# Two-layer block: routed experts with rotary attention, then a selective state-space mixer

A Trainium2 kernel in raw Bass, and a series of changes to it. Each change is traced through the code, then its result is given.

`layer_kernel` runs three blocks in turn: `route_block` assigns tokens to expert slots, `attend_block` computes attention and the expert layers, and `mix_block` runs the state-space layer with a quantised projection. In `attend_block` the engines loop over eight sequences, and each sequence also carries two experts. Queries and keys are split into three bf16 parts, stored to DRAM through `parts`, and stacked into 96 rows of `q_st` and `k_st`, so that one matmul sums six part products. A first score pass, `scores`, serves the row maxima; these are placed in three more rows of `q_st`, and `scores_t` recomputes the transposed scores for the exponential. The engines and the DMAs that SP issues are ordered by explicit semaphores with counts that accumulate over the sequences, and the eight banks of `ps` are shared by all stages.

## The inputs

The reference program's inputs, by name, type and shape:

~~~text
L0_attn_x: float32 [8, 512, 256]
L0_attn_Wq: float32 [256, 256]
L0_attn_Wk: float32 [256, 256]
L0_attn_Wv: float32 [256, 256]
L0_ffn_gate_w: float32 [16, 256]
L0_ffn_w1: float32 [16, 256, 1024]
L0_ffn_w2: float32 [16, 1024, 256]
L1_attn_in_proj_w: float32 [1024, 256]
L1_attn_conv1d_w: float32 [512, 4]
L1_attn_conv1d_b: float32 [512]
L1_attn_x_proj_w: float32 [48, 512]
L1_attn_dt_proj_w: float32 [512, 16]
L1_attn_dt_proj_b: float32 [512]
L1_attn_A_log: float32 [512, 16]
L1_attn_D_param: float32 [512]
L1_attn_out_proj_w: float32 [256, 512]
L1_ffn_weight: float32 [256, 256]
L1_ffn_bias: float32 [256]
~~~

## The kernel

This version passes the check below. Parts that the changes do not touch are left out, as marked.

~~~python
from contextlib import ExitStack
import concourse.bass as bass
from concourse import mybir
F32 = mybir.dt.float32
BF16 = mybir.dt.bfloat16
I32 = mybir.dt.int32
U32 = mybir.dt.uint32
ALU = mybir.AluOpType
ACT = mybir.ActivationFunctionType
AX = mybir.AxisListType
P = 128
BATCH, SEQ, DM = 8, 512, 256
TT = SEQ // P
NT = BATCH * TT
KD = DM // P
HEADS, HD = 16, 16
GH = 4
GROUPS = HEADS // GH
VW = 32
EXPERTS, HID = 16, 1024
HC = HID // P
CAP = int(1.25 * BATCH * SEQ / EXPERTS)
SLOTS = EXPERTS * CAP
SLOT_TILES = [(0, P), (P, P), (2 * P, CAP - 2 * P)]
DI = 512
DC = DI // P
NS = 16
DTR = 16
TAPS = 4
NG = 4
EPS = 1e-5
SCALE = HD ** -0.5
QB = 32
NBLK = DM // QB
GRID_MAX = 7.5
K_PARTS = [0, 1, 2, 0, 1, 0]
Q_PARTS = [0, 0, 0, 1, 1, 2]
STACK = HD * len(K_PARTS)
MROWS = 3
def route_block(nc, io, sb):
    with ExitStack() as ctx:
        def buf(name, shape, dt=F32):
            return ctx.enter_context(nc.sbuf_tensor(name, shape, dt))
        def sem(name):
            return ctx.enter_context(nc.semaphore(name))
        x_in = buf("x_in", [P, NT, DM])
        stats = buf("stats", [P, TT, 6])
        moments = buf("moments", [P, NT, 2])
        mom_cur = buf("mom_cur", [P, TT, 2])
        rstd = buf("rstd", [P, NT])
        power = buf("power", [P, NT])
        xn_cur = buf("xn_cur1", [P, TT, DM])
        xn_t = buf("xn_t1", [P, KD, SEQ])
        gate_t = buf("gate_t", [P, KD, EXPERTS])
        tri = buf("tri", [P, P])
        ones = buf("ones", [P, P])
        rev = buf("rev", [P, EXPERTS])
        logits = buf("logits", [P, NT, EXPERTS])
        work = buf("work", [P, NT, EXPERTS])
        onehot = buf("onehot", [P, NT, EXPERTS])
        place = buf("place", [P, NT, EXPERTS])
        total = buf("total", [P, NT, EXPERTS])
        zero_nt = buf("zero_nt", [P, NT])
        top = buf("top", [P, NT])
        rank = buf("rank", [P, NT])
        slot = buf("slot", [P, NT])
        keep = buf("keep", [P, NT])
        zeros = buf("zeros", [P, 2560])
        xt_ps = ctx.enter_context(nc.psum_tensor("xt_ps1", [P, KD, SEQ], F32))
        lg_ps = ctx.enter_context(nc.psum_tensor("lg_ps", [P, TT, EXPERTS], F32))
        cum_ps = ctx.enter_context(nc.psum_tensor("cum_ps", [P, NT, EXPERTS], F32))
        tot_ps = ctx.enter_context(nc.psum_tensor("tot_ps", [P, NT, EXPERTS], F32))
# ... lines 73 to 91 left out
        with nc.Block() as block:
# ... lines 93 to 109 left out
            def _(dve):
# ... lines 111 to 137 left out
                wide = [P, NT, EXPERTS]
                top_w = top[:, :].unsqueeze(2).broadcast_to(wide)
                rev_w = rev[:, :].unsqueeze(1).broadcast_to(wide)
                nc.vector.tensor_tensor(work[:, :, :], logits[:, :, :], top_w, ALU.is_equal)
                nc.vector.tensor_tensor(place[:, :, :], logits[:, :, :], top_w, ALU.subtract).then_inc(top_ready, 1)
# ... lines 143 to 146 left out
                dve.drain()
                nc.vector.tensor_tensor(onehot[:, :, :], rev_w, rank[:, :].unsqueeze(2).broadcast_to(wide),
                                        ALU.is_equal).then_inc(onehot_ready, 1)
                dve.wait_ge(exp_ready, 1)
# ... lines 151 to 229 left out
def attend_block(nc, io, sb):
    with ExitStack() as ctx:
        def buf(name, shape, dt=F32):
            return ctx.enter_context(nc.sbuf_tensor(name, shape, dt))
        def sem(name):
            return ctx.enter_context(nc.semaphore(name))
# ... lines 236 to 241 left out
        rope_c = buf("rope_c", [P, 2, SEQ])
        parts = buf("parts", [P, 3, 4, SEQ], BF16)
        q_st = buf("q_st", [P, HEADS, SEQ], BF16)
        k_st = buf("k_st", [P, HEADS, SEQ], BF16)
        v = buf("v", [P, TT, HEADS, VW])
        m = buf("m", [P, 2, TT, GH])
        nil = buf("nil", [P, TT, GH])
        m_rest = buf("m_rest", [P, TT, GH])
        m_parts = buf("m_parts", [P, TT, MROWS, GH], BF16)
        m_row = buf("m_row", [MROWS * GH, SEQ], BF16)
        prob = buf("prob", [P, 5, 2, SEQ])
        o_sb = buf("o_sb", [P, SEQ])
        inv = buf("inv", [P, TT, GH])
        att = buf("att", [P, TT, DM])
        x_res = buf("x_res", [P, TT, DM])
        w1 = buf("w1", [P, 2, KD, HID])
        w2 = buf("w2", [P, 2, HC, DM])
        rows = buf("rows", [P, 2, len(SLOT_TILES), DM])
        rows_t = buf("rows_t", [P, KD, CAP])
        hid = buf("hid", [P, HC, CAP])
        e_out = buf("e_out", [P, 2, len(SLOT_TILES), DM])
        rope_s = e_out[:, :, :, :].rearrange("p i j d -> p (i j d)")[:, 0:2 * SEQ].rearrange("p (u t) -> p u t", t=SEQ)
        ps = ctx.enter_context(nc.psum_tensor("ps2", [P, 8, SEQ], F32))
        const_loaded = sem("const_loaded2")
        set_up = sem("set_up2")
        xn_copied = sem("xn_copied2")
        xt_done = sem("xt_done2")
        xt_copied = sem("xt_copied2")
        qk_done = sem("qk_done")
        rope_done = sem("rope_done")
        parts_ready = sem("parts_ready")
        parts_stored = sem("parts_stored")
        stacked = [sem("stacked_a"), sem("stacked_b")]
        v_done = sem("v_done")
        v_copied = sem("v_copied")
        s_done = sem("s_done")
        s_reduced = sem("s_reduced")
        m_split = sem("m_split")
        m_turned = sem("m_turned")
        m_row_ready = sem("m_row_ready")
        m_stored = sem("m_stored")
        m_placed = sem("m_placed")
        st_done = sem("st_done")
        prob_ready = sem("prob_ready")
        pv_done = sem("pv_done")
        o_copied = sem("o_copied")
        o_turned = sem("o_turned")
        o_scaled = sem("o_scaled")
        x_loaded = sem("x_loaded2")
        x1_ready = sem("x1_ready")
        x1_stored = sem("x1_stored")
        w_loaded = [sem("w_loaded_a"), sem("w_loaded_b")]
        rows_turned = sem("rows_turned")
        rows_copied = sem("rows_copied")
        hid_done = sem("hid_done")
        hid_ready = sem("hid_ready")
        e_done = sem("e_done")
        e_copied = sem("e_copied")
        e_stored = sem("e_stored")
        ST = [0, 2]
        S0 = 4
        PV = 6
        TURN = 7
        V0 = 0
        ROWS = [2, 0]
        HIDE = [0, 2]
        E_OUT = [(4, 5), (6, 3)]
        STEPS = 2 * TT
        ALL = GROUPS * STEPS
        LOOK = 15
        PB = 5
        PVS = ALL // 2
        PROJECT_AT = [21, 22, 24, 25]
        NEXT = 18
        TURN_AT = [(g + 1) * STEPS - LOOK + 2 for g in range(1, GROUPS)]
        TILES = len(SLOT_TILES)
        with nc.Block() as block:
            @block.sync
            def _(sp):
                sp.dma_start(attn_w[:, :, :], io["attn_w"].rearrange("(k p) c -> p k c", p=P)).then_inc(const_loaded, 16)
                sp.dma_start(cos[:, :], io["cos"]).then_inc(const_loaded, 16)
                sp.dma_start(sin[:, :], io["sin"]).then_inc(const_loaded, 16)
                sp.sem_inc(x1_stored, 16)
                def load_expert(i, e):
                    sp.dma_start(w1[:, i, :, :], io["w1"][e].rearrange("(k p) h -> p k h", p=P)).then_inc(w_loaded[i], 16)
                    sp.dma_start(w2[:, i, :, :], io["w2"][e].rearrange("(k p) d -> p k d", p=P)).then_inc(w_loaded[i], 16)
                    for j, (s0, n) in enumerate(SLOT_TILES):
                        sp.dma_start(rows[0:n, i, j, :], io["dispatch"][bass.ds(e * CAP + s0, n), :]).then_inc(w_loaded[i], 16)
                def sequence(b, more):
                    for side in range(2):
                        sp.wait_ge(parts_ready, b * 2 + side + 1)
                        for part in range(3):
                            sp.dma_start(io["parts"][part, 2 * side:2 * side + 2].rearrange("u p t -> p u t"),
                                         parts[:, part, 2 * side:2 * side + 2, :]).then_inc(parts_stored, 16)
                    sp.wait_ge(v_done, b * 2 + 2)
                    sp.wait_ge(parts_stored, b * 96 + 96)
                    for half in range(2):
                        for st, u, order in ((q_st, half, Q_PARTS), (k_st, 2 + half, K_PARTS)):
                            for j, part in enumerate(order):
                                sp.dma_start(st[j * HD:(j + 1) * HD, half * HEADS // 2:(half + 1) * HEADS // 2, :],
                                             io["parts"][part, u].rearrange("(h d) t -> d h t", d=HD)).then_inc(stacked[half], 16)
                    sp.wait_ge(x1_ready, b + 1)
                    sp.wait_ge(x1_stored, b * 16 + 16)
                    sp.dma_start(x_res[:, :, :], io["x"][b].rearrange("(t p) c -> p t c", p=P)).then_inc(x_loaded, 16)
                    for i in range(2):
                        for j, (s0, n) in enumerate(SLOT_TILES):
                            sp.wait_ge(e_copied, (2 * b + i) * TILES + j + 1)
                            sp.dma_start(io["expert_out"][bass.ds((2 * b + i) * CAP + s0, n), :], e_out[0:n, i, j, :]).then_inc(e_stored, 16)
                        sp.wait_ge(e_stored, (2 * b + i + 1) * TILES * 16)
                        if more:
                            load_expert(i, 2 * b + 2 + i)
                        if i == 0:
                            place_maxima(b, 0)
                    for g in range(1, GROUPS):
                        place_maxima(b, g)
                    sp.wait_ge(x1_ready, b + 2)
                    sp.dma_start(io["x1"][b], att[:, :, :]).then_inc(x1_stored, 16)
                def place_maxima(b, g):
                    sp.wait_ge(m_row_ready, b * GROUPS + g + 1)
                    sp.dma_start(io["maxima"], m_row[:, :]).then_inc(m_stored, 16)
                    sp.wait_ge(m_stored, (b * GROUPS + g + 1) * 16)
                    sp.dma_start(q_st[STACK:STACK + MROWS, g * GH:(g + 1) * GH, :],
                                 io["maxima"].rearrange("(r h) t -> r h t", h=GH)).then_inc(m_placed, 16)
                for i in range(2):
                    load_expert(i, i)
                with sp.Fori(0, BATCH - 1) as b:
                    sequence(b, True)
                sequence(BATCH - 1, False)
                sp.wait_ge(x1_stored, BATCH * 16 + 16)
                sp.wait_ge(e_stored, EXPERTS * TILES * 16)
            @block.gpsimd
            def _(pool):
                nc.gpsimd.memset(v[:, :, :, HD:VW], 0.0)
                pool.drain()
                nc.gpsimd.memset(v[:, :, :, HD:HD + 1], 1.0)
                pool.drain()
                nc.gpsimd.memset(k_st[STACK:P, :, :], -1.0)
                pool.drain()
                nc.gpsimd.memset(nil[:, :, :], 0.0)
# ... lines 381 to 383 left out
                nc.gpsimd.memset(sb["pick"][:, :, :], 0.0)
                for part in range(3):
                    pool.drain()
                    nc.gpsimd.affine_select(out=sb["pick"][:, :, :], in_=sb["pick"][:, :, :], compare_op=ALU.not_equal, fill=1.0,
                                            base=-part * 2 * NS, pattern=[[-1, 2 * NS], [0, P]], channel_multiplier=1)
                pool.drain()
                pool.sem_inc(x1_ready, 1)
# ... lines 391 to 410 left out
            def _(act):
                def copy_turned(b):
                    for k in range(KD):
                        act.wait_ge(xt_done, b * KD + k + 1)
                        nc.scalar.activation(xn_t[:, k, :], ps[:, S0 + k, :], ACT.Copy).then_inc(xt_copied, 1)
                copy_turned(0)
                with act.Fori(0, BATCH) as b:
                    for i in range(2):
                        act.wait_ge(v_done, b * 2 + i + 1)
                        nc.scalar.activation(v[:, 2 * i:2 * i + 2, :, 0:HD],
                                             ps[:, V0 + i, :].rearrange("p (t h d) -> p t h d", t=2, d=HD), ACT.Copy).then_inc(v_copied, 1)
                    for i in range(2):
                        for k in range(KD):
                            act.wait_ge(rows_turned, (2 * b + i) * KD + k + 1)
                            nc.scalar.activation(rows_t[:, k, :], ps[:, ROWS[i] + k, 0:CAP], ACT.Copy).then_inc(rows_copied, 1)
                        for h in range(HC):
                            act.wait_ge(hid_done, (2 * b + i) * HC + h + 1)
                            nc.scalar.activation(hid[:, h, :], ps[:, HIDE[i] + h % 2, 0:CAP], ACT.Relu).then_inc(hid_ready, 1)
                    def take_maxima(g):
                        act.wait_ge(m_turned, b * GROUPS + g + 2)
                        if g:
                            act.wait_ge(m_stored, (b * GROUPS + g) * 16)
                        nc.scalar.activation(m_row[:, :], ps[0:MROWS * GH, TURN, :], ACT.Copy).then_inc(m_row_ready, 1)
                    def take_values(g):
                        act.wait_ge(pv_done, b * PVS + (g + 1) * TT)
                        nc.scalar.activation(o_sb[:, :], ps[:, PV, :], ACT.Copy).then_inc(o_copied, 1)
# ... lines 437 to 451 left out
            def _(dve):
                dve.sem_inc(o_scaled, 1)
                dve.wait_ge(const_loaded, 48)
                def rope(b, side):
                    for i in range(2):
                        u = 2 * side + i
                        dve.wait_ge(qk_done, b * 4 + u + 1)
                        nc.vector.tensor_tensor(rope_c[:, i, :], ps[:, S0 + u % 2, :], cos[:, :], ALU.mult)
                        nc.vector.stream_shuffle(rope_s[:, i, :], ps[:, S0 + u % 2, :], [c ^ 1 for c in range(32)]).then_inc(rope_done, 1)
                    dve.drain()
                    nc.vector.tensor_tensor(rope_s[:, :, :], rope_s[:, :, :], sin[:, :].unsqueeze(1).broadcast_to([P, 2, SEQ]), ALU.mult)
                    dve.drain()
                    nc.vector.tensor_tensor(rope_c[:, :, :], rope_c[:, :, :], rope_s[:, :, :], ALU.add)
                    dve.drain()
                    hi, mid, lo = (parts[:, p, 2 * side:2 * side + 2, :] for p in range(3))
                    nc.vector.tensor_copy(hi, rope_c[:, :, :])
                    dve.drain()
# ... lines 469 to 476 left out
                with dve.Fori(0, BATCH) as b:
                    def take_expert(i):
                        for j, (s0, n) in enumerate(SLOT_TILES):
                            if j % 2 == 0:
                                dve.wait_ge(e_done, (2 * b + i) * 2 + j // 2 + 2)
                            nc.vector.tensor_copy(e_out[0:n, i, j, :], ps[0:n, E_OUT[i][j // 2], (j % 2) * DM:(j % 2) * DM + DM]).then_inc(e_copied, 1)
                    def finish(g):
                        dve.wait_ge(o_turned, b * GROUPS + g + 1)
                        o = ps[:, TURN, :].rearrange("p (t h d) -> p t h d", t=TT, d=VW)
                        nc.vector.reciprocal(inv[:, :, :], o[:, :, :, HD])
                        dve.drain()
                        for t in range(TT):
                            r = nc.vector.tensor_tensor(
                                att[:, t, g * GH * HD:(g + 1) * GH * HD].rearrange("p (h d) -> p h d", d=HD),
                                o[:, t, :, 0:HD], inv[:, t, :].unsqueeze(2).broadcast_to([P, GH, HD]), ALU.mult)
                        r.then_inc(o_scaled, 1)
                        dve.drain()
# ... lines 494 to 513 left out
            def _(pe):
# ... lines 515 to 518 left out
                def turn_tokens(b):
                    pe.wait_ge(xn_copied, b + 1)
                    for k in range(KD):
                        for t in range(TT):
                            x = nc.tensor.transpose(ps[:, S0 + k, t * P:(t + 1) * P], xn_cur[:, t, k * P:(k + 1) * P],
                                                    sb["ident"][:, :])
                        x.then_inc(xt_done, 1)
# ... lines 526 to 534 left out
                def values():
                    for t in range(TT):
                        for k in range(KD):
                            x = nc.tensor.matmul(ps[:, V0 + t // 2, (t % 2) * DM:(t % 2) * DM + DM], xn_t[:, k, t * P:(t + 1) * P],
                                                 attn_w[:, k, 2 * DM:3 * DM], start=(k == 0), stop=(k == KD - 1))
                        if t % 2:
                            x.then_inc(v_done, 1)
# ... lines 542 to 545 left out
                with pe.Fori(0, BATCH) as b:
                    def turn_rows(i):
                        pe.wait_ge(w_loaded[i], (b + 1) * 16 * (2 + TILES))
                        for k in range(KD):
                            for j, (s0, n) in enumerate(SLOT_TILES):
                                x = nc.tensor.transpose(ps[:, ROWS[i] + k, s0:s0 + n], rows[0:n, i, j, k * P:(k + 1) * P], sb["ident"][0:n, 0:n])
                            x.then_inc(rows_turned, 1)
                    def hide(i, h):
                        if h == 0:
                            pe.wait_ge(rows_copied, (2 * b + i + 1) * KD)
                        if h >= 2:
                            pe.wait_ge(hid_ready, (2 * b + i) * HC + h - 1)
                        for k in range(KD):
                            x = nc.tensor.matmul(ps[:, HIDE[i] + h % 2, 0:CAP], w1[:, i, k, h * P:(h + 1) * P], rows_t[:, k, :],
                                                 start=(k == 0), stop=(k == KD - 1))
                        x.then_inc(hid_done, 1)
                    def expert_out(i, j, hs):
                        if j == 0 and hs[0] == 0:
                            pe.wait_ge(hid_ready, (2 * b + i + 1) * HC)
                        s0, n = SLOT_TILES[j]
                        for h in hs:
                            x = nc.tensor.matmul(ps[0:n, E_OUT[i][j // 2], (j % 2) * DM:(j % 2) * DM + DM], hid[:, h, s0:s0 + n],
                                                 w2[:, i, h, :], start=(h == 0), stop=(h == HC - 1))
                        if j and h == HC - 1:
                            x.then_inc(e_done, 1)
                    def scores(n, i):
                        g, s = n // STEPS, n % STEPS
                        qt, pair = s // 2, s % 2
                        if n:
                            pe.wait_ge(s_reduced, 2 * (b * ALL + n) + i - 1)
                        if n == ALL // 2 and i == 0:
                            pe.wait_ge(stacked[1], (b + 1) * 16 * 2 * len(K_PARTS))
                        h = g * GH + 2 * pair + i
                        nc.tensor.matmul(ps[:, S0 + i, :], q_st[0:STACK, h, qt * P:(qt + 1) * P], k_st[0:STACK, h, :],
                                         start=True, stop=True).then_inc(s_done, 1)
                    def turn_maxima(g):
                        pe.wait_ge(m_split, b * GROUPS + g + 1)
                        if g == GROUPS - 1:
                            pe.wait_ge(o_scaled, b * GROUPS + 2)
                        for t in range(TT):
                            x = nc.tensor.matmul(ps[0:MROWS * GH, TURN, t * P:(t + 1) * P],
                                                 m_parts[:, t, :, :].rearrange("p r h -> p (r h)"), ident16[:, :],
                                                 start=True, stop=True)
                        x.then_inc(m_turned, 1)
                    def scores_t(n):
                        g, s = n // STEPS, n % STEPS
                        kt, pair = s // 2, s % 2
                        if n >= 2:
                            pe.wait_ge(prob_ready, b * ALL + n - 1)
                        if s == 0:
                            pe.wait_ge(m_placed, (b * GROUPS + g + 1) * 16)
                        for i in range(2):
                            h = g * GH + 2 * pair + i
                            x = nc.tensor.matmul(ps[:, ST[n % 2] + i, :], k_st[0:STACK + MROWS, h, kt * P:(kt + 1) * P],
                                                 q_st[0:STACK + MROWS, h, :], start=True, stop=True)
                        x.then_inc(st_done, 1)
                    def weigh(k):
                        g, kt = k // TT, k % TT
                        pe.wait_ge(prob_ready, b * ALL + 2 * k + 2)
                        if kt == 0 and g:
                            pe.wait_ge(o_copied, b * GROUPS + g)
                        for r in range(GH):
                            x = nc.tensor.matmul(ps[r * VW:(r + 1) * VW, PV, :], v[:, kt, g * GH + r, :],
                                                 prob[:, (2 * k + r // 2) % PB, r % 2, :], start=(kt == 0), stop=(kt == TT - 1))
                        x.then_inc(pv_done, 1)
                    def turn_values(g):
                        pe.wait_ge(o_copied, b * GROUPS + g + 1)
                        pe.wait_ge(m_row_ready, b * GROUPS + min(g + 3, GROUPS))
                        if g:
                            pe.wait_ge(o_scaled, b * GROUPS + g + 1)
                        for t in range(TT):
                            x = nc.tensor.transpose(ps[:, TURN, t * P:(t + 1) * P], o_sb[:, t * P:(t + 1) * P], sb["ident"][:, :])
                        x.then_inc(o_turned, 1)
                    turn_rows(0)
                    pe.wait_ge(v_copied, b * 2 + 2)
                    for h in range(HC):
                        hide(0, h)
                    pe.wait_ge(rope_done, b * 4 + 4)
                    for j in range(TILES):
                        expert_out(0, j, range(HC))
                    pe.wait_ge(stacked[0], (b + 1) * 16 * 2 * len(K_PARTS))
                    pe.wait_ge(e_copied, (2 * b + 1) * TILES)
                    for n in range(LOOK):
                        scores(n, 0)
                        scores(n, 1)
                        if n == 0:
                            turn_rows(1)
                        elif n <= HC:
                            hide(1, n - 1)
                        elif n <= HC + 2 * TILES:
                            j, half = (n - HC - 1) // 2, (n - HC - 1) % 2
                            expert_out(1, j, range(half * HC // 2, (half + 1) * HC // 2))
                        if n == STEPS + 1:
                            turn_maxima(0)
                    for n in range(ALL):
                        if n == 1:
                            pe.wait_ge(e_copied, (2 * b + 2) * TILES)
                        scores_t(n)
                        if n + LOOK < ALL:
                            scores(n + LOOK, 0)
                        if n >= 4 and n % 2 == 0:
                            weigh((n - 4) // 2)
                        g, s = n // STEPS, n % STEPS
                        if g and s == 4:
                            turn_values(g - 1)
                        if n + LOOK < ALL:
                            scores(n + LOOK, 1)
                        if n + 1 in TURN_AT:
                            turn_maxima(TURN_AT.index(n + 1) + 1)
# ... lines 655 to 664 left out
def mix_block(nc, io, sb):
    with ExitStack() as ctx:
        def buf(name, shape, dt=F32):
            return ctx.enter_context(nc.sbuf_tensor(name, shape, dt))
        def sem(name):
            return ctx.enter_context(nc.semaphore(name))
# ... lines 671 to 708 left out
        ps = ctx.enter_context(nc.psum_tensor("ps3", [P, 8, SEQ], F32))
        SPREAD, TURN = 4, 6
# ... lines 711 to 756 left out
        CONSTS = 11
        PIECES = NS // NG * DC
        UNITS = PIECES
        HALVES = 2
        def run(eng, step):
            step(0, lambda K, k: k, True, False)
            with eng.Fori(0, (BATCH - 2) // 2) as i:
                step(1, lambda K, k: i * (2 * K) + (K + k), False, False)
                step(0, lambda K, k: i * (2 * K) + (2 * K + k), False, False)
            step(1, lambda K, k: (BATCH - 1) * K + k, False, True)
        def after(at):
            return lambda K, k: at(K, K + k)
        def before(at):
            return lambda K, k: at(K, k - K)
        FIRST = lambda K, k: k
        FINAL = lambda K, k: (BATCH - 1) * K + k
        def quantise(dve, k, tiles):
# ... lines 774 to 789 left out
            elif k == 3:
                nc.vector.tensor_tensor(blk, blk, rec.unsqueeze(2).broadcast_to(wide), ALU.mult)
            elif k == 4:
                nc.vector.tensor_scalar(scr.bitcast(I32), halves.bitcast(I32), 0x7F800000, None, ALU.bitwise_and)
# ... lines 794 to 801 left out
            else:
                return nc.vector.tensor_tensor(blk, blk, amax.unsqueeze(2).broadcast_to(wide), ALU.mult)
        QUANT_STEPS = 10
        with nc.Block() as block:
            @block.sync
            def _(sp):
                for dst, src in ((in_w[:, :, :], io["in_proj_t"].rearrange("(k p) c -> p k c", p=P)),
                                 (conv_w[:, :, :], io["conv_w"]), (conv_b[:, :, :], io["conv_b"]),
                                 (x_w[:, :, :], io["x_proj_t"]), (dt_w[:, :], io["dt_proj_t"]), (dt_b[:, :, :], io["dt_b"]),
                                 (a_neg[:, :, :], io["a_log"]), (d_par[:, :, :], io["d_param"]), (out_w[:, :, :], io["out_proj_t"]),
                                 (xn[:, 0:2, :], io["fw"].rearrange("(t p) c -> p t c", p=P)),
                                 (bias[:, :], io["fbias"].broadcast_to([P, DM]))):
                    sp.dma_start(dst, src).then_inc(const_loaded, 16)
                sp.dma_start(x2[:, :, :], io["x1"][0]).then_inc(x1_loaded, 16)
                def load(b, src):
                    sp.wait_ge(xn_ready, b(1, 1))
                    sp.wait_ge(res_ready, b(1, 1))
                    sp.dma_start(x2[:, :, :], src).then_inc(x1_loaded, 16)
                def store(b, par, dst):
                    sp.wait_ge(out_ready, b(HALVES, HALVES))
                    sp.dma_start(dst.rearrange("(t p) c -> p t c", p=P), res[:, par, :, :]).then_inc(out_stored, 16)
# ... lines 823 to 838 left out
            def _(pool):
# ... lines 840 to 848 left out
                def root(f):
                    pool.wait_ge(var_ready, f(1, 1))
                    nc.gpsimd.tensor_tensor(rstd[:, :], rstd[:, :], neg_half[:, :], ALU.pow).then_inc(rstd_ready, 1)
                def add_bias(f, par, stored):
                    if stored:
                        pool.wait_ge(out_stored, f(16, -16))
                    pool.wait_ge(x2_ready, f(1, 1))
                    nc.gpsimd.tensor_tensor(res[:, par, :, :], x2[:, :, :], bias[:, :].unsqueeze(1).broadcast_to([P, TT, DM]),
                                            ALU.add).then_inc(res_ready, 1)
                def scale_input(f, par):
                    pool.wait_ge(delta_ready, f(1, 1))
                    nc.gpsimd.tensor_tensor(du[:, par, :, :], delta[:, par, :, :], u[:, :, :], ALU.mult)
                    pool.drain()
                def step(par, at, first, last):
                    f = after(at)
                    for n in range(PIECES):
# ... lines 865 to 869 left out
                        nc.gpsimd.tensor_tensor(work[:, n % 4, :, :], bc[:, g % 2, 0, :, :],
                                                du[:, par, c, :].unsqueeze(1).broadcast_to([P, NG, SEQ]), ALU.mult).then_inc(drive_ready, 1)
                        if last:
                            continue
# ... lines 874 to 906 left out
                def copy_turned(f, par):
                    for k in range(KD):
                        act.wait_ge(xt_done, f(KD, k + 1))
                        nc.scalar.activation(xn_t[:, par, k, :], ps[:, TURN + k, :], ACT.Copy).then_inc(xt_copied, 1)
                def take_x(f, c):
                    act.wait_ge(in_done, f(DC, c + 1))
                    bank = ps[:, TURN + c % 2, :]
                    nc.scalar.activation(x_pad[:, c, TAPS - 1:], bank, ACT.Copy)
                    nc.scalar.activation(u[:, c, :], bank, ACT.Identity, scale=conv_w[:, c, TAPS - 1:TAPS],
                                         bias=conv_b[:, c, :]).then_inc(in_taken, 1)
                def silu_u(f):
                    act.wait_ge(conv_done, f(DC, DC))
                    nc.scalar.activation(u[:, :, :], u[:, :, :], ACT.Silu).then_inc(u_ready, 1)
                def copy_dt(f):
                    act.wait_ge(xp_done, f(1, 1))
                    nc.scalar.activation(dt_low[:, :], ps[2 * NS:2 * NS + DTR, TURN, :], ACT.Copy).then_inc(dt_copied, 1)
                def take_dt(f, par, c):
                    act.wait_ge(dt_done, f(DC, c + 1))
                    nc.scalar.activation(delta[:, par, c, :], ps[:, TURN + 1 - c % 2, :], ACT.Identity, bias=dt_b[:, c, :]).then_inc(dt_taken, 1)
                def log_part(par):
                    act.drain()
                    nc.scalar.activation(du[:, par, :, :], delta[:, par, :, :], ACT.Abs)
                    act.drain()
                    nc.scalar.activation(du[:, par, :, :], du[:, par, :, :], ACT.Exp, scale=-1.0)
                    act.drain()
                    nc.scalar.activation(du[:, par, :, :], du[:, par, :, :], ACT.Ln, bias=1.0).then_inc(log_ready, 1)
# ... lines 933 to 939 left out
                def copy_quant(at, par):
                    for k in range(KD):
                        act.wait_ge(quant_turned, at(KD, k + 1))
                        nc.scalar.activation(quant_t[:, par, k, :], ps[:, TURN + k, :], ACT.Copy).then_inc(quant_copied, 1)
                def take_z(at, c):
                    act.wait_ge(z_done, at(DC, c + 1))
                    nc.scalar.activation(sz[:, c, :], ps[:, TURN + 1 - c % 2, :], ACT.Copy).then_inc(z_taken, 1)
# ... lines 947 to 1003 left out
            def _(dve):
# ... lines 1005 to 1015 left out
                def variance():
                    dve.drain()
                    for t in range(TT):
                        nc.vector.bn_aggr(moments[:, t, :], stats[:, t, :])
                    dve.drain()
                    nc.vector.tensor_scalar(rstd[:, :], moments[:, :, 1], EPS, None, ALU.add).then_inc(var_ready, 1)
                def normalise(f):
                    dve.wait_ge(rstd_ready, f(1, 1))
                    for t in range(TT):
                        r = nc.vector.tensor_scalar(xn[:, t, :], x2[:, t, :], moments[:, t, 0:1], rstd[:, t:t + 1],
                                                    ALU.subtract, ALU.mult)
                    r.then_inc(xn_ready, 1)
# ... lines 1028 to 1047 left out
                def softplus(f, par):
                    dve.wait_ge(log_ready, f(1, 1))
                    nc.vector.scalar_tensor_tensor(delta[:, par, :, :], delta[:, par, :, :], 0.0, du[:, par, :, :],
                                                   ALU.max, ALU.add).then_inc(delta_ready, 1)
                def read(at, n):
                    g = n // DC
                    dve.wait_ge(state_ready, at(PIECES, n + 1))
                    if n % DC == 0:
                        dve.wait_ge(bc_ready, at(UNITS, 4 * g + 4))
                    nc.vector.tensor_tensor(work[:, n % 4, :, :], work[:, n % 4, :, :], bc[:, g % 2, 1, :, :], ALU.mult).then_inc(read_ready, 1)
                def gate_y(at, c):
                    dve.wait_ge(summed, at(PIECES, PIECES - DC + c + 1))
                    dve.wait_ge(sz_ready, at(1, 1))
                    nc.vector.tensor_tensor(sz[:, c, :], ps[:, c, :], sz[:, c, :], ALU.mult).then_inc(y_ready, 1)
                def finish(at, par, h):
                    dve.wait_ge(out_done, at(HALVES, h + 1))
                    half = res[:, par, 2 * h:2 * h + 2, :]
                    nc.vector.tensor_tensor(half, half, ps[:, TURN + h, :].rearrange("p (t d) -> p t d", d=DM), ALU.add).then_inc(out_ready, 1)
                def step(par, at, first, last):
                    f, p = after(at), before(at)
# ... lines 1068 to 1133 left out
            def _(pe):
                def turn(src, done):
                    for k in range(KD):
                        for t in range(TT):
                            x = nc.tensor.transpose(ps[:, TURN + k, t * P:(t + 1) * P], src[:, t, k * P:(k + 1) * P], sb["ident"][:, :])
                        x.then_inc(done, 1)
                def in_proj(bank, col, par, done):
                    for k in range(KD):
                        x = nc.tensor.matmul(ps[:, bank, :], in_w[:, k, col:col + P], xn_t[:, par, k, :], start=(k == 0), stop=(k == KD - 1))
                    x.then_inc(done, 1)
                def project_x(f, par, c):
                    if c == 0:
                        pe.wait_ge(xt_copied, f(KD, KD))
                    if c >= 2:
                        pe.wait_ge(in_taken, f(DC, c - 1))
                    in_proj(TURN + c % 2, c * P, par, in_done)
                def project_z(at, par, c):
                    if c >= 2:
                        pe.wait_ge(z_taken, at(DC, c - 1))
                    in_proj(TURN + 1 - c % 2, DI + c * P, par, z_done)
                def project_bc(f):
                    pe.wait_ge(u_ready, f(1, 1))
                    for c in range(DC):
                        x = nc.tensor.matmul(ps[0:2 * NS + DTR, TURN, :], x_w[:, c, :], u[:, c, :], start=(c == 0), stop=(c == DC - 1))
                    x.then_inc(xp_done, 1)
# ... lines 1159 to 1177 left out
                def sum_states(at, n):
                    pe.wait_ge(read_ready, at(PIECES, n + 1))
                    for j in range(NG):
                        x = nc.tensor.matmul(ps[:, n % DC, :], sb["ident"][:, :], work[:, n % 4, j, :],
                                             start=False, stop=(n >= PIECES - DC and j == NG - 1))
                    x.then_inc(summed, 1)
# ... lines 1184 to 1245 left out
                pe.wait_ge(w_quant, 1)
                for k in range(KD):
                    for t in range(KD):
                        x = nc.tensor.transpose(ps[:, TURN + k, t * P:(t + 1) * P], xn[:, t, k * P:(k + 1) * P], sb["ident"][:, :])
                    x.then_inc(w_turned, 1)
                pe.wait_ge(w_copied, KD)
                pe.wait_ge(set_up, 1)
                pe.wait_ge(xn_ready, 1)
                turn(xn, xt_done)
                for c in range(DC):
                    project_x(FIRST, 0, c)
                pe.wait_ge(in_taken, DC)
                project_bc(FIRST)
                project_dt(FIRST)
                for n in range(4):
                    spread(FIRST, 0, n)
                pe.wait_ge(diag_ready, 1)
                run(pe, step)
                sum_states(FINAL, PIECES - 1)
                pe.wait_ge(z_taken, BATCH * DC)
                pe.wait_ge(y_ready, BATCH * DC)
                for t in range(TT):
                    out_proj(1, t)
_INS = ["x", "attn_w", "cos", "sin", "gate_t", "w1", "w2", "in_proj_t", "conv_w", "conv_b", "x_proj_t", "dt_proj_t",
        "dt_b", "a_log", "d_param", "out_proj_t", "fw", "fbias", "ident", "tri", "rev"]
def layer_kernel(nc, io):
    io["dispatch"] = nc.dram_tensor("dispatch", (SLOTS, DM), F32, kind="Internal").ap()
    io["expert_out"] = nc.dram_tensor("expert_out", (SLOTS + P, DM), F32, kind="Internal").ap()
    io["parts"] = nc.dram_tensor("qk_parts", (3, 4, P, SEQ), BF16, kind="Internal").ap()
    io["maxima"] = nc.dram_tensor("maxima", (MROWS * GH, SEQ), BF16, kind="Internal").ap()
    io["x1"] = nc.dram_tensor("x1", (BATCH, P, TT, DM), F32, kind="Internal").ap()
    with ExitStack() as ctx:
        sb = {
            "ident": ctx.enter_context(nc.sbuf_tensor("ident_sb", [P, P], F32)),
            "slot": ctx.enter_context(nc.sbuf_tensor("slot_sb", [P, NT], I32)),
            "gate": ctx.enter_context(nc.sbuf_tensor("gate_sb", [P, NT], F32)),
        }
        sb["pick"] = ctx.enter_context(nc.sbuf_tensor("pick_sb", [3 * 2 * NS, 2 * NS, P], BF16))
        with nc.sbuf_tensor("xn_sb", [P, NT + TT, DM], F32) as xn:
            sb["xn"] = xn
            route_block(nc, io, sb)
            attend_block(nc, io, sb)
        mix_block(nc, io, sb)
def layout(inputs):
    import numpy as np
    i = {k: np.asarray(v) for k, v in inputs.items()}
    wq, wk, wv = i["L0_attn_Wq"], i["L0_attn_Wk"], i["L0_attn_Wv"]
    pos = np.arange(SEQ, dtype=np.float32)
    inv = np.power(np.float32(10000.0), np.float32(-2.0) * np.arange(HD // 2, dtype=np.float32) / np.float32(HD)).astype(np.float32)
    ang = pos[:, None] * inv[None, :]
    cos = np.tile(np.repeat(np.cos(ang), 2, axis=-1).T, (P // HD, 1))
    sin = np.tile(np.repeat(np.sin(ang), 2, axis=-1).T, (P // HD, 1))
    sin = sin * np.where(np.arange(P) % 2 == 0, -1.0, 1.0)[:, None]
    chan = lambda a: np.ascontiguousarray(a.reshape(DC, P, -1).transpose(1, 0, 2))
    order = np.concatenate([np.arange(DTR, DTR + 2 * NS), np.arange(DTR)])
    return {
        "x": i["L0_attn_x"],
# ... lines 1303 to 1305 left out
        "in_proj_t": i["L1_attn_in_proj_w"].T, "conv_w": chan(i["L1_attn_conv1d_w"]), "conv_b": chan(i["L1_attn_conv1d_b"]),
        "x_proj_t": chan(i["L1_attn_x_proj_w"][order].T), "dt_proj_t": i["L1_attn_dt_proj_w"].T,
        "dt_b": chan(i["L1_attn_dt_proj_b"]), "a_log": chan(i["L1_attn_A_log"]), "d_param": chan(i["L1_attn_D_param"]),
        "out_proj_t": chan(i["L1_attn_out_proj_w"].T), "fw": i["L1_ffn_weight"], "fbias": i["L1_ffn_bias"].reshape(1, DM),
        "ident": np.eye(P, dtype=np.float32), "tri": np.triu(np.ones((P, P), np.float32)),
        "rev": np.tile(EXPERTS - np.arange(EXPERTS, dtype=np.float32), (P, 1)),
    }
def kernel(**inputs):
# ... lines 1314 to 1318 left out
    io = {k: nc.dram_tensor(f"in_{k}", arrays[f"in_{k}"].shape, mybir.dt.from_np(arrays[f"in_{k}"].dtype),
                            kind="ExternalInput").ap() for k in _INS}
    io["out"] = nc.dram_tensor("out_0", (BATCH, SEQ, DM), F32, kind="ExternalOutput").ap()
    layer_kernel(nc, io)
# ... lines 1323 to 1325 left out
~~~

## The check

Each version is built for the chip and then run in the instruction-level simulator with its race detector on. The run must end, and the outputs must be finite and agree with the reference within bounds. A version can fail by a data race (a PSUM bank conflict among them), a semaphore race, a deadlock, NaN or inf, wrong values, a read of memory that it has not written, or a refusal by the build. The simulator fills memory that was never written with NaN and refuses most reads of bytes that still belong to an earlier tile.

## Change 1, to the kernel above

~~~diff
--- before.py
+++ after.py
@@ -574,7 +574,7 @@
                         if n:
                             pe.wait_ge(s_reduced, 2 * (b * ALL + n) + i - 1)
                         if n == ALL // 2 and i == 0:
-                            pe.wait_ge(stacked[1], (b + 1) * 16 * 2 * len(K_PARTS))
+                            pe.wait_ge(stacked[1], (b + 1) * 16 * 6)
                         h = g * GH + 2 * pair + i
                         nc.tensor.matmul(ps[:, S0 + i, :], q_st[0:STACK, h, qt * P:(qt + 1) * P], k_st[0:STACK, h, :],
                                          start=True, stop=True).then_inc(s_done, 1)
~~~

This change lowers the count of `stacked[1]` that `scores` waits for at `n == ALL // 2` from `(b + 1) * 16 * 2 * len(K_PARTS)` to `(b + 1) * 16 * 6`. Two things are to be checked: whether the new count implies that every copy incrementing `stacked[1]` in sequence `b` has landed, and whether it exceeds, for every `b`, what earlier sequences already added.

Per sequence SP issues twelve second-half copies, 192 on `stacked[1]`, and the wait now asks for 96(b + 1). At b = 0 six copies' worth meets it, so the count does not imply that all twelve landed. Earlier sequences have added 192b, which is no less than 96(b + 1) from b = 1 on. Neither place orders the copies.

A third line does. After the copies SP stores `e_out` in pieces of 128, 128 and 64 partitions, then passes `sp.wait_ge(e_stored, (2 * b + i + 1) * TILES * 16)` before `place_maxima(b, 0)`. Each store uses all 16 DMA engines. The Trainium skill ("DMA: Bandwidth & Descriptors") says that an engine consumes a ring in order and that its semaphore increment lands after all its earlier writes. The copies, issued earlier by SP, have thus landed.

`scores_t(0)` waits for `m_placed`, which sequence b raises only behind that wait. `scores(16, 0)`, the first to read head 8, follows at n = 1 and finds 192(b + 1) already counted.

Verdict: it passes the check.

Result: the version passed the check.

## Change 2, on top of change 1

~~~diff
--- before.py
+++ after.py
@@ -33,9 +33,8 @@
 QB = 32
 NBLK = DM // QB
 GRID_MAX = 7.5
-K_PARTS = [0, 1, 2, 0, 1, 0]
-Q_PARTS = [0, 0, 0, 1, 1, 2]
-STACK = HD * len(K_PARTS)
+STACK_ROW = [0, 3 * HD, 5 * HD]
+STACK = 6 * HD
 MROWS = 3
 def route_block(nc, io, sb):
     with ExitStack() as ctx:
@@ -331,15 +330,18 @@
                     for side in range(2):
                         sp.wait_ge(parts_ready, b * 2 + side + 1)
                         for part in range(3):
-                            sp.dma_start(io["parts"][part, 2 * side:2 * side + 2].rearrange("u p t -> p u t"),
-                                         parts[:, part, 2 * side:2 * side + 2, :]).then_inc(parts_stored, 16)
+                            for u in (2 * side, 2 * side + 1):
+                                sp.dma_start(io["parts"][part, u].rearrange("d h t -> h d t"), parts[:, part, u, :]).then_inc(parts_stored, 16)
                     sp.wait_ge(v_done, b * 2 + 2)
-                    sp.wait_ge(parts_stored, b * 96 + 96)
+                    sp.wait_ge(parts_stored, (b + 1) * 16 * 12)
                     for half in range(2):
-                        for st, u, order in ((q_st, half, Q_PARTS), (k_st, 2 + half, K_PARTS)):
-                            for j, part in enumerate(order):
-                                sp.dma_start(st[j * HD:(j + 1) * HD, half * HEADS // 2:(half + 1) * HEADS // 2, :],
-                                             io["parts"][part, u].rearrange("(h d) t -> d h t", d=HD)).then_inc(stacked[half], 16)
+                        heads = slice(half * HEADS // 2, (half + 1) * HEADS // 2)
+                        for r in range(3):
+                            rows_r = slice(STACK_ROW[r], STACK_ROW[r] + (3 - r) * HD)
+                            src = io["parts"].rearrange("n u d h t -> n u d (h t)")
+                            q_src = src[r, half].unsqueeze(0).broadcast_to([3 - r, HD, HEADS // 2 * SEQ])
+                            sp.dma_start(q_st[rows_r, heads, :].rearrange("p h t -> p (h t)"), q_src).then_inc(stacked[half], 16)
+                            sp.dma_start(k_st[rows_r, heads, :].rearrange("p h t -> p (h t)"), src[0:3 - r, 2 + half]).then_inc(stacked[half], 16)
                     sp.wait_ge(x1_ready, b + 1)
                     sp.wait_ge(x1_stored, b * 16 + 16)
                     sp.dma_start(x_res[:, :, :], io["x"][b].rearrange("(t p) c -> p t c", p=P)).then_inc(x_loaded, 16)
@@ -623,7 +625,7 @@
                     pe.wait_ge(rope_done, b * 4 + 4)
                     for j in range(TILES):
                         expert_out(0, j, range(HC))
-                    pe.wait_ge(stacked[0], (b + 1) * 16 * 2 * len(K_PARTS))
+                    pe.wait_ge(stacked[0], (b + 1) * 16 * 6)
                     pe.wait_ge(e_copied, (2 * b + 1) * TILES)
                     for n in range(LOOK):
                         scores(n, 0)
@@ -1271,7 +1273,7 @@
 def layer_kernel(nc, io):
     io["dispatch"] = nc.dram_tensor("dispatch", (SLOTS, DM), F32, kind="Internal").ap()
     io["expert_out"] = nc.dram_tensor("expert_out", (SLOTS + P, DM), F32, kind="Internal").ap()
-    io["parts"] = nc.dram_tensor("qk_parts", (3, 4, P, SEQ), BF16, kind="Internal").ap()
+    io["parts"] = nc.dram_tensor("qk_parts", (3, 4, HD, P // HD, SEQ), BF16, kind="Internal").ap()
     io["maxima"] = nc.dram_tensor("maxima", (MROWS * GH, SEQ), BF16, kind="Internal").ap()
     io["x1"] = nc.dram_tensor("x1", (BATCH, P, TT, DM), F32, kind="Internal").ap()
     with ExitStack() as ctx:
~~~

This change stores `io["parts"]` with the head channel ahead of the head, and fills `q_st` and `k_st` with three broader copies each per half. Two things are to be checked: whether each stacked row of `q_st` and `k_st` holds the same channel of the intended part pair for every head, and whether the waits on `parts_stored` and `stacked` match the new numbers of copies.

Partition h * 16 + d of `parts` is stored through `rearrange("d h t -> h d t")`, so DRAM entry [part, u, d, h] is channel d of local head h. Row blocks start at 0, 48 and 80. For r = 0, 1, 2 `q_src` repeats part r 3 - r times, giving query parts 0, 0, 0, 1, 1, 2; `src[0:3 - r, 2 + half]` gives key parts 0, 1, 2, 0, 1, 0. Inside each 16-row block the row is d in both tensors, and `(h t)` covers the eight heads of `heads`. Every row pairs equal channels of the six intended part pairs.

A sequence issues 2 * 3 * 2 = 12 stores, the number in `(b + 1) * 16 * 12`, so the DRAM reads follow every store. Each half issues 3 * 2 = 6 copies, 96 in all. Earlier sequences left 96b, so both waits at `(b + 1) * 16 * 6` need all six. Sequence b + 1 cannot contribute: on SP its copies follow `place_maxima(b, 3)`, fed by `turn_maxima(3)` at n = 18, past both waits.

Verdict: it passes the check.

Result: the version passed the check.

## Change 3, to the kernel above

~~~diff
--- before.py
+++ after.py
@@ -623,7 +623,7 @@
                     pe.wait_ge(rope_done, b * 4 + 4)
                     for j in range(TILES):
                         expert_out(0, j, range(HC))
-                    pe.wait_ge(stacked[0], (b + 1) * 16 * 2 * len(K_PARTS))
+                    pe.wait_ge(stacked[0], (b + 1) * 16 * 6)
                     pe.wait_ge(e_copied, (2 * b + 1) * TILES)
                     for n in range(LOOK):
                         scores(n, 0)
~~~

This change lowers the count of `stacked[0]` that the tensor engine awaits before its first `scores` of a sequence from `(b + 1) * 16 * 2 * len(K_PARTS)` to `(b + 1) * 16 * 6`. Two things are to be checked: whether earlier sequences' increments leave the new count unmet when sequence `b` begins, and whether all first-half rows of `q_st` and `k_st` have landed when `scores` reads them.

In each sequence SP issues six first-half copies into `q_st` and then six into `k_st`, and each adds 16 to `stacked[0]`, 192 in all. When sequence b begins the semaphore has received 192b. The new count 96(b + 1) is unmet only at b = 0; at b = 1 both numbers are 192, so from then on the wait holds nothing back.

At b = 0 the wait needs 96 of 192. No wait separates the twelve copies, so the six `q_st` copies alone can supply it, and so can increments of the six `k_st` copies mixed in. PE's other waits in the loop body before `scores(0, 0)` are on `w_loaded`, `v_copied`, `rows_copied`, `hid_ready`, `rope_done` and `e_copied`; none is raised behind the completion of these copies. The `m_placed` wait stands in `scores_t(0)`, after the whole `LOOK` loop.

`scores(0, 0)` reads all 96 rows of `k_st[0:STACK, h, :]`. The wait can pass with those rows still unwritten, a semaphore race in the first sequence.

Verdict: it fails with a semaphore race.

Result: the version failed with a semaphore race.

~~~text
SemaphoreRace: PE (I-1959) waits for semaphore $128 stacked_a >= 96, which can be met by SP (I-528) (incremented it to 16), SP (I-529) (incremented it to 32), SP (I-530) (incremented it to 48), SP (I-531) (incremented it to 64), SP (I-532) (incremented it to 80), SP (I-533) (incremented it to 96) and also by SP (I-534) (incremented it to 112), SP (I-535) (incremented it to 128), SP (I-536) (incremented it to 144), SP (I-537) (incremented it to 160), SP (I-538) (incremented it to 176), SP (I-539) (incremented it to 192): on hardware the wait may pass after either.
~~~
